# A change to a kernel

A Trainium2 kernel in raw Bass. Each change is traced through the code before it is run; then its result is given, and at the end why.

## The inputs

From the reference program:

~~~python
kernel_name = 'mk_prb_d1_jaxref_r8_58298f'
_drawn_inputs = setup_inputs
def setup_inputs(seed: int=0):
    np.random.seed(seed)
    _w = jnp.asarray
    def _L0_attn_setup():
        import jax, jax.numpy as jnp
        import numpy as np
        N_HEAD = 16
        key = jax.random.key(seed)
        k1, k2, k3, k4, k5 = jax.random.split(key, 5)
        B, T, C = (8, 256, 128)
        hs = C // N_HEAD
        return {'ids': jax.random.normal(k1, (B, T, C), dtype=jnp.float32), 'qkv_w': jax.random.normal(k2, (3 * hs, C), dtype=jnp.float32) * C ** (-0.5), 'qkv_b': jax.random.normal(k3, (3 * hs,), dtype=jnp.float32) * 0.02, 'proj_w': jax.random.normal(k4, (C, C), dtype=jnp.float32) * C ** (-0.5), 'proj_b': jax.random.normal(k5, (C,), dtype=jnp.float32) * 0.02}
    _L0_attn_in = _L0_attn_setup()
    def _L0_ffn_setup():
        import jax, jax.numpy as jnp
        import numpy as np
        B, T, D, FF, E, TOP_K = (4, 256, 128, 512, 8, 2)
        key = jax.random.key(seed)
        k0, k1, k2, k3 = jax.random.split(key, 4)
        x = jax.random.normal(k0, (B, T, D), dtype=jnp.float32)
        router_w = jax.random.normal(k1, (E, D), dtype=jnp.float32) * D ** (-0.5)
        w1 = jax.random.normal(k2, (E, D, FF), dtype=jnp.float32) * D ** (-0.5)
        w2 = jax.random.normal(k3, (E, FF, D), dtype=jnp.float32) * FF ** (-0.5)
        return {'x': x, 'router_w': router_w, 'w1': w1, 'w2': w2}
    _L0_ffn_in = _L0_ffn_setup()
    _d = {'L0_attn_ids': _L0_attn_in['ids'], 'L0_attn_qkv_w': _L0_attn_in['qkv_w'], 'L0_attn_qkv_b': _L0_attn_in['qkv_b'], 'L0_attn_proj_w': _L0_attn_in['proj_w'], 'L0_attn_proj_b': _L0_attn_in['proj_b'], 'L0_ffn_router_w': _L0_ffn_in['router_w'], 'L0_ffn_w1': _L0_ffn_in['w1'], 'L0_ffn_w2': _L0_ffn_in['w2']}
    _x0 = _d['L0_attn_ids']
    _d['L0_attn_ids'] = jax.random.normal(jax.random.fold_in(jax.random.key(seed), 1), (16, 256, 128), dtype=_x0.dtype)
    del _x0
    return _d
def setup_inputs(seed=0):
    import zlib
    import numpy as np
    out = dict(_drawn_inputs(seed))
    spreads = {}
    factors = {'L0_attn_proj_b': 198.065,
     'L0_ffn_router_w': 8.0,
     'L0_ffn_w1': 7.826,
     'L0_ffn_w2': 7.146,
     'L0_attn_qkv_b': 2.726}
    for name, (base, spread) in spreads.items():
        noise = np.random.default_rng([zlib.crc32(name.encode()), seed]).standard_normal(out[name].shape)
        drawn = base * np.exp(spread * noise) if base else spread * noise
        out[name] = jnp.asarray(drawn.astype(out[name].dtype))
    for name, factor in factors.items():
        out[name] = (out[name] * factor).astype(out[name].dtype)
    return out
~~~

## The kernel

This version passes the check below.

~~~python
from contextlib import ExitStack
import concourse.bass as bass
from concourse import mybir
ALU = mybir.AluOpType
ACT = mybir.ActivationFunctionType
AX = mybir.AxisListType
F32 = mybir.dt.float32
BF16 = mybir.dt.bfloat16
I32 = mybir.dt.int32
U32 = mybir.dt.uint32
P = 128
EPS = 1e-5
FILL = -3.0e38
class Steps:
    def __init__(self, engine, semaphore):
        self.engine, self.semaphore, self.count, self.base = engine, semaphore, 0, 0
    def end(self, instruction):
        instruction.then_inc(self.semaphore, 1)
        self.count += 1
    def settle(self):
        self.engine.wait_ge(self.semaphore, self.base + self.count)
def layer_program(nc, ids, qkv_w, qkv_b, proj_w, proj_b, router_w, w1, w2, out):
    B, T, D = ids.shape
    HS = qkv_w.shape[0] // 3
    NH = D // HS
    KROW, VROW, RROW = 32, 64, 72
    ROWS = RROW + router_w.shape[0]
    E, _, FF = w1.shape
    N = B * T
    NT = N // P
    TG = 4
    NG = NT // TG
    ITEMS = 2 * NT
    CT = ITEMS // E
    HALF = 512
    HT = HALF // P
    PLACES = 2 * N // P
    EARLY = 2 * CT
    RAMP = 16
    FC = FF // P
    BT = T // P
    PAIRS = B // 2
    assert D == P and T == 2 * P and NG == E and PAIRS == NG and B == 2 * E and CT * P == 2 * HALF and HS == 8 and E == 8
    x_rows = ids.rearrange("b t d -> (b t) d").rearrange("(i p) d -> p i d", p=P)
    out_rows = out.rearrange("b t d -> (b t) d").rearrange("(i p) d -> p i d", p=P)
    xn_dram = nc.dram_tensor("xn_scratch", [N, D], F32).ap()
    xn_rows = xn_dram.rearrange("(i p) d -> p i d", p=P)
    y_dram = nc.dram_tensor("y_scratch", [2 * N, D], F32).ap()
    y_rows = y_dram.rearrange("(k i p) d -> p k i d", k=2, p=P)
    w1_rows = w1.rearrange("e d f -> d e f")
    w2_rows = w2.rearrange("e (c p) d -> p e c d", p=P)
    with ExitStack() as ctx:
        def sb(name, shape, dt=F32):
            return ctx.enter_context(nc.sbuf_tensor(name, shape, dt))
        def sem(name):
            return ctx.enter_context(nc.semaphore(name))
        bank = [ctx.enter_context(nc.psum_tensor(f"bank{n}", [P, 512], F32)) for n in range(8)]
        turn_ps, mid_ps, y_ps, back_ps = bank[0:2], bank[2:4], bank[4:6], bank[6:8]
        x_all = sb("x_all", [P, NT, D])
        base = sb("base", [P, NT, D])
        qkv_t = sb("qkv_t", [P, N])
        logits = sb("logits", [P, NT, E])
        stats = sb("stats", [P, 2, TG, 6])
        mv = sb("mv", [P, 2, TG, 2])
        eps = sb("eps", [P, TG])
        var_eps = sb("var_eps", [P, 2, TG])
        power = sb("power", [P, TG])
        rstd = sb("rstd", [P, 2, TG])
        xn = sb("xn", [P, 2, TG, D])
        xn_t = sb("xn_t", [P, 2, TG * P])
        w_in = sb("w_in", [P, D])
        w_in_t = sb("w_in_t", [P, P])
        in_bias = sb("in_bias", [P, 1])
        proj_in = sb("proj_in", [P, D])
        proj_sum = sb("proj_sum", [P, HS])
        proj_t = sb("proj_t", [P, D])
        out_bias = sb("out_bias", [P, D])
        ident = sb("ident", [P, P])
        not_before = sb("not_before", [P, P], BF16)
        ones = sb("ones", [P, P], BF16)
        lane = sb("lane", [P, 1])
        item_tile = sb("item_tile", [P, ITEMS], BF16)
        prefer = sb("prefer", [P, E])
        best = sb("best", [P, 2, NT])
        hit = sb("hit", [P, 2, NT, E])
        hit_rank = sb("hit_rank", [P, NT])
        choice = sb("choice", [P, 2, NT, E])
        rest = sb("rest", [P, NT, E])
        chosen = sb("chosen", [P, E * NT], BF16)
        through = sb("through", [P, E * NT])
        place = sb("place", [P, E * NT])
        zeros = sb("zeros", [P, E * NT])
        pos = sb("pos", [P, ITEMS])
        pos_i = sb("pos_i", [P, ITEMS], I32)
        lo_i = sb("lo_i", [P, ITEMS], I32)
        hi_i = sb("hi_i", [P, ITEMS], I32)
        lo = sb("lo", [P, ITEMS], BF16)
        hi = sb("hi", [P, ITEMS], BF16)
        late = sb("late", [P, 2 * NT * D])
        y_in = late[:].rearrange("p (k i d) -> p k i d", k=2, i=NT)
        ramp = late[:, 0:P * ITEMS // 2].bitcast(BF16).rearrange("p (h j) -> p h j", j=ITEMS)
        lo_hot = late[:, P * ITEMS // 2:P * ITEMS].bitcast(BF16).rearrange("p (h j) -> p h j", j=ITEMS)
        hi_hot = sb("hi_hot", [P, PLACES, ITEMS], BF16)
        hi_val = sb("hi_val", [P, 2, PLACES, ITEMS], BF16)
        part = sb("part", [P, 2, PLACES])
        item = sb("item", [P, PLACES])
        second = sb("second", [P, PLACES])
        item_u = sb("item_u", [P, PLACES], U32)
        token_u = sb("token_u", [P, PLACES], U32)
        gap = sb("gap", [P, NT])
        weight = sb("weight", [P, 2, NT])
        wsum = sb("wsum", [P, NT])
        w1_s = [sb(f"w1_s{s}", [P, FF]) for s in range(2)]
        w2_s = [sb(f"w2_s{s}", [P, FC, D]) for s in range(2)]
        token_s = [sb(f"token_s{s}", [P, CT], U32) for s in range(2)]
        item_s = [sb(f"item_s{s}", [P, CT], U32) for s in range(2)]
        rows_s = [sb(f"rows_s{s}", [P, CT, D]) for s in range(2)]
        rows_t = sb("rows_t", [P, 2, HALF])
        mid = sb("mid", [P, FC, HALF])
        y_t = sb("y_t", [P, 2, HALF])
        y_s = [sb(f"y_s{s}", [P, CT, D]) for s in range(2)]
        k_s = [sb(f"k_s{s}", [P, 2 * T]) for s in range(2)]
        v_s = [sb(f"v_s{s}", [P, 2 * T]) for s in range(2)]
        vp_s = [sb(f"vp_s{s}", [P, 2 * BT, D]) for s in range(2)]
        wei_s = [[sb(f"wei_s{s}{a}", [P, 3 * P]) for a in range(2)] for s in range(2)]
        x_in = [sem(f"x_in{g}") for g in range(NG)]
        x_ready = sem("x_ready")
        w_in_zero = sem("w_in_zero")
        bias_zero = sem("bias_zero")
        w_in_in = sem("w_in_in")
        small_in = sem("small_in")
        proj_loaded = sem("proj_loaded")
        consts = sem("consts")
        pool_step = sem("pool_step")
        dve_step = sem("dve_step")
        held = sem("held")
        held_pe = sem("held_pe")
        mv_ready = sem("mv_ready")
        var_ready = sem("var_ready")
        rstd_ready = sem("rstd_ready")
        xn_ready = sem("xn_ready")
        xn_stored = [sem(f"xn_stored{s}") for s in range(2)]
        w_in_turned = sem("w_in_turned")
        w_in_ready = sem("w_in_ready")
        proj_summed = sem("proj_summed")
        proj_turned = sem("proj_turned")
        proj_ready = sem("proj_ready")
        xn_turned = sem("xn_turned")
        xn_t_ready = sem("xn_t_ready")
        logits_done = sem("logits_done")
        logits_ready = sem("logits_ready")
        qkv_done = sem("qkv_done")
        qkv_ready = sem("qkv_ready")
        kv_in = [sem(f"kv_in{s}") for s in range(2)]
        chosen_ready = sem("chosen_ready")
        counted = sem("counted")
        gap_ready = sem("gap_ready")
        gap_exp = sem("gap_exp")
        hot_ready = sem("hot_ready")
        listed = sem("listed")
        list_ready = sem("list_ready")
        w_loaded = [sem(f"w_loaded{s}") for s in range(2)]
        gathered = [[sem(f"gathered{s}{c}") for c in range(2)] for s in range(2)]
        scattered = [sem(f"scattered{s}") for s in range(2)]
        rows_turned = sem("rows_turned")
        rows_t_ready = sem("rows_t_ready")
        mid_done = sem("mid_done")
        mid_ready = sem("mid_ready")
        y_t_done = sem("y_t_done")
        y_t_ready = sem("y_t_ready")
        y_turned = sem("y_turned")
        y_ready = sem("y_ready")
        y_free = sem("y_free")
        ramp_start = sem("ramp_start")
        kv_zero = sem("kv_zero")
        proj_zero = sem("proj_zero")
        wei_done = sem("wei_done")
        wei_out = sem("wei_out")
        wei_ready = sem("wei_ready")
        vp_done = sem("vp_done")
        vp_ready = sem("vp_ready")
        att_done = sem("att_done")
        att_out = sem("att_out")
        x_added = sem("x_added")
        scaled = sem("scaled")
        weights_ready = sem("weights_ready")
        out_bias_in = sem("out_bias_in")
        combined = sem("combined")
        out_stored = sem("out_stored")
        block = ctx.enter_context(nc.Block())
        @block.sync
        def _(sp):
            for g in range(NG // 2):
                sp.dma_start(x_all[:, g * TG:(g + 1) * TG, :], x_rows[:, g * TG:(g + 1) * TG, :]).then_inc(x_in[g], 16)
            def keys_values(i, p):
                at = i * (2 * T)
                sp.dma_start(k_s[p][0:HS, :], qkv_t[KROW:KROW + HS, bass.ds(at, 2 * T)]).then_inc(kv_in[p], 16)
                sp.dma_start(v_s[p][0:HS, :], qkv_t[VROW:VROW + HS, bass.ds(at, 2 * T)]).then_inc(kv_in[p], 16)
            sp.wait_ge(kv_zero, 4)
            for s in range(2):
                sp.sem_inc(xn_stored[s], 16)
            AHEAD = 5
            for g in range(-AHEAD, NG):
                if g + AHEAD < NG:
                    sp.wait_ge(x_in[g + AHEAD], 16)
                    sp.sem_inc(x_ready, 1)
                if g >= 0:
                    sp.wait_ge(xn_ready, g + 1)
                    sp.dma_start(xn_rows[:, g * TG:(g + 1) * TG, :], xn[:, g % 2, :, :]).then_inc(xn_stored[g % 2], 16)
                if g in (3, 4):
                    sp.wait_ge(qkv_ready, g - 2)
                    keys_values(g - 3, g - 3)
            for s in range(2):
                sp.dma_start(w1_s[s][:], w1_rows[:, s, :]).then_inc(w_loaded[s], 16)
                sp.dma_start(w2_s[s][:], w2_rows[:, s, :, :]).then_inc(w_loaded[s], 16)
            sp.wait_ge(qkv_ready, NG)
            with sp.Fori(1, PAIRS // 2) as j:
                for p in range(2):
                    sp.wait_ge(vp_done, j * 2 + (p - 1))
                    keys_values(j * 2 + p, p)
            with sp.Fori(0, E // 2 - 1) as it:
                for s in range(2):
                    e = it * 2 + (2 + s)
                    sp.wait_ge(y_t_done, it * 4 + (2 + 2 * s))
                    sp.dma_start(w1_s[s][:], w1_rows[:, bass.ds(e, 1), :]).then_inc(w_loaded[s], 16)
                    sp.dma_start(w2_s[s][:], w2_rows[:, bass.ds(e, 1), :, :]).then_inc(w_loaded[s], 16)
            for s in range(2):
                sp.wait_ge(scattered[s], 16 * CT * E // 2)
            for g in range(NG):
                for k in range(2):
                    sp.dma_start(y_in[:, k, g * TG:(g + 1) * TG, :],
                                 y_rows[:, k, g * TG:(g + 1) * TG, :]).then_inc(x_in[g], 16)
            for g in range(NG):
                sp.wait_ge(combined, g + 1)
                sp.dma_start(out_rows[:, g * TG:(g + 1) * TG, :], base[:, g * TG:(g + 1) * TG, :]).then_inc(out_stored, 16)
            sp.wait_ge(out_stored, 16 * NG)
        @block.gpsimd
        def _(pool):
            step = Steps(pool, pool_step)
            nc.gpsimd.memset(w_in[:], 0.0).then_inc(w_in_zero, 1)
            nc.gpsimd.memset(in_bias[:], 0.0).then_inc(bias_zero, 1)
            nc.gpsimd.memset(power[:], -0.5)
            nc.gpsimd.memset(eps[:], EPS)
            step.end(nc.gpsimd.memset(ident[:], 0.0))
            step.settle()
            nc.gpsimd.affine_select(out=ident[:], in_=ident[:], compare_op=ALU.not_equal, fill=1.0, base=0,
                                    pattern=[[-1, P]], channel_multiplier=1).then_inc(consts, 1)
            nc.gpsimd.iota(ramp[:, 0:RAMP, :], [[1, RAMP], [0, ITEMS]], base=0, channel_multiplier=0,
                           allow_small_or_imprecise_dtypes=True).then_inc(ramp_start, 1)
            for s in range(2):
                nc.gpsimd.memset(k_s[s][:], 0.0).then_inc(kv_zero, 1)
                nc.gpsimd.memset(v_s[s][:], 0.0).then_inc(kv_zero, 1)
            nc.gpsimd.memset(proj_t[:], 0.0).then_inc(proj_zero, 1)
            with pool.Fori(0, NG // 2) as it:
                for s in range(2):
                    g = it * 2 + s
                    pool.wait_ge(mv_ready, g + 1)
                    nc.gpsimd.tensor_tensor(var_eps[:, s, :], mv[:, s, :, 1], eps[:], ALU.add).then_inc(var_ready, 1)
                    pool.wait_ge(var_ready, g + 1)
                    nc.gpsimd.tensor_tensor(rstd[:, s, :], var_eps[:, s, :], power[:], ALU.pow).then_inc(rstd_ready, 1)
            nc.gpsimd.memset(not_before[:], -1.0)
            nc.gpsimd.memset(ones[:], 1.0)
            nc.gpsimd.memset(zeros[:], 0.0)
            nc.gpsimd.iota(item_tile[:], [[1, ITEMS]], base=0, channel_multiplier=0, allow_small_or_imprecise_dtypes=True)
            nc.gpsimd.iota(lane[:], [[0, 1]], base=0, channel_multiplier=1, allow_small_or_imprecise_dtypes=True)
            step.end(nc.gpsimd.iota(prefer[:], [[-1, E]], base=E, channel_multiplier=0,
                                    allow_small_or_imprecise_dtypes=True))
            step.settle()
            nc.gpsimd.affine_select(out=not_before[:], in_=not_before[:], compare_op=ALU.is_ge, fill=0.0,
                                    base=0, pattern=[[-1, P]], channel_multiplier=1).then_inc(consts, 1)
            def mask(i, p):
                for a in range(2):
                    pool.wait_ge(wei_out, i * 2 + (a + 1))
                    pool.sem_inc(held, 1)
                    diagonal = wei_s[p][a][:].rearrange("p (b t) -> p b t", t=P)[:, 0:3:2, :]
                    nc.gpsimd.affine_select(out=diagonal, in_=diagonal, compare_op=ALU.is_ge, fill=0.0, base=0,
                                            pattern=[[0, 2], [1, P]], channel_multiplier=-1).then_inc(wei_ready, 1)
            with pool.Fori(0, PAIRS // 2 - 1) as j:
                for p in range(2):
                    mask(j * 2 + p, p)
            pool.sem_inc(y_free, 2)
            def take_tokens(e, s):
                step.end(nc.gpsimd.tensor_copy(token_s[s][:], token_u[:, bass.ds(e * CT, CT)]))
                step.settle()
                pool.sem_inc(held, 1)
            def gather(s, first=0, end=CT):
                for t in range(first, end):
                    nc.gpsimd.indirect_dma_start(
                        out=rows_s[s][:, t, :], out_offset=None, in_=xn_dram,
                        in_offset=bass.IndirectOffsetOnAxis(ap=token_s[s][:, t:t + 1], axis=0),
                    ).then_inc(gathered[s][t // HT], 16)
            def scatter(e, s):
                step.end(nc.gpsimd.tensor_copy(item_s[s][:], item_u[:, bass.ds(e * CT, CT)]))
                step.settle()
                for c in range(2):
                    pool.wait_ge(y_ready, e * 2 + (c + 3))
                    pool.sem_inc(held, 1)
                    for t in range(c * HT, (c + 1) * HT):
                        nc.gpsimd.indirect_dma_start(
                            out=y_dram, out_offset=bass.IndirectOffsetOnAxis(ap=item_s[s][:, t:t + 1], axis=0),
                            in_=y_s[s][:, t, :], in_offset=None,
                        ).then_inc(scattered[s], 16)
            pool.wait_ge(list_ready, 1)
            for s in range(2):
                pool.wait_ge(xn_stored[s], 16 * (NG // 2 + 1))
            take_tokens(0, 0)
            gather(0, 0, 3)
            mask(PAIRS - 2, 0)
            gather(0, 3, 7)
            mask(PAIRS - 1, 1)
            gather(0, 7, CT)
            take_tokens(1, 1)
            gather(1)
            pool.wait_ge(list_ready, 2)
            def exchange(e, s):
                pool.wait_ge(rows_turned, e * 2 + 2)
                take_tokens(e + 2, s)
                gather(s)
            def confirm(s, count):
                pool.wait_ge(scattered[s], count * (16 * CT))
                pool.sem_inc(y_free, 1)
            exchange(0, 0)
            scatter(0, 0)
            start = step.count
            with pool.Fori(0, (E - 4) // 2) as it:
                step.base = it * 4
                for s in (1, 0):
                    e = it * 2 + (2 - s)
                    exchange(e, s)
                    confirm(1 - s, it + 1)
                    scatter(e, s)
                assert step.count == start + 4
            step.base, step.count = 0, start + 4 * ((E - 4) // 2)
            exchange(E - 3, 1)
            confirm(0, E // 2 - 1)
            scatter(E - 3, 1)
            confirm(1, E // 2 - 1)
            scatter(E - 2, 0)
            scatter(E - 1, 1)
        @block.scalar
        def _(act):
            act.wait_ge(w_in_zero, 1)
            act.dma_start(w_in[0:HS, :], qkv_w[0:HS, :]).then_inc(w_in_in, 16)
            act.dma_start(w_in[KROW:KROW + HS, :], qkv_w[HS:2 * HS, :]).then_inc(w_in_in, 16)
            act.dma_start(w_in[VROW:VROW + HS, :], qkv_w[2 * HS:3 * HS, :]).then_inc(w_in_in, 16)
            act.dma_start(w_in[RROW:ROWS, :], router_w).then_inc(w_in_in, 16)
            for g in range(NG // 2, NG):
                act.dma_start(x_all[:, g * TG:(g + 1) * TG, :], x_rows[:, g * TG:(g + 1) * TG, :]).then_inc(x_in[g], 16)
            act.wait_ge(bias_zero, 1)
            act.dma_start(in_bias[0:HS, :], qkv_b[0:HS].unsqueeze(1)).then_inc(small_in, 16)
            act.dma_start(in_bias[KROW:KROW + HS, :], qkv_b[HS:2 * HS].unsqueeze(1)).then_inc(small_in, 16)
            act.dma_start(in_bias[VROW:VROW + HS, :], qkv_b[2 * HS:3 * HS].unsqueeze(1)).then_inc(small_in, 16)
            act.sem_inc(att_out, 2)
            def xn_t_out(g, s):
                act.wait_ge(xn_turned, g + 3)
                nc.scalar.copy(xn_t[:, s, :], turn_ps[s][:]).then_inc(xn_t_ready, 1)
            def features_out(g, s):
                act.wait_ge(logits_done, g + 1)
                nc.scalar.copy(logits[:, bass.ds(g * TG, TG), :],
                               y_ps[s][:, 0:TG * E].rearrange("p (t c) -> p t c", t=TG)).then_inc(logits_ready, 1)
                act.wait_ge(qkv_done, g + 1)
                nc.scalar.activation(qkv_t[:, bass.ds(g * (TG * P), TG * P)], mid_ps[s][:],
                                     ACT.Identity, bias=in_bias[:, 0:1]).then_inc(qkv_ready, 1)
            xn_t_out(0, 0)
            act.dma_start(proj_in[:], proj_w).then_inc(proj_loaded, 16)
            act.dma_start(out_bias[:], proj_b.unsqueeze(0).to_broadcast([P, D])).then_inc(out_bias_in, 16)
            act.wait_ge(small_in, 48)
            with act.Fori(0, NG // 2 - 1) as it:
                for s in range(2):
                    g = it * 2 + s
                    xn_t_out(g + 1, 1 - s)
                    features_out(g, s)
            xn_t_out(NG - 1, 1)
            features_out(NG - 2, 0)
            features_out(NG - 1, 1)
            act.wait_ge(proj_turned, 1)
            act.wait_ge(proj_zero, 1)
            nc.scalar.copy(proj_t[0:HS, :], back_ps[0][0:HS, 0:P]).then_inc(proj_ready, 1)
            def scores_out(i, p):
                for a in range(2):
                    act.wait_ge(wei_done, i * 2 + (a + 1))
                    nc.scalar.copy(wei_s[p][a][:], turn_ps[a][:, 0:3 * P]).then_inc(wei_out, 1)
            def values_out(i, p):
                act.wait_ge(vp_done, i + 1)
                nc.scalar.copy(vp_s[p][:].rearrange("p t d -> p (t d)"), mid_ps[p][:]).then_inc(vp_ready, 1)
            def attention_out(i, p):
                for a in range(2):
                    act.wait_ge(att_done, i * 2 + (a + 1))
                    nc.scalar.copy(base[:, bass.ds(i * (2 * BT) + a * BT, BT), :],
                                   y_ps[a][:, 0:BT * D].rearrange("p (t d) -> p t d", t=BT)).then_inc(att_out, 1)
            scores_out(0, 0)
            values_out(0, 0)
            with act.Fori(0, PAIRS // 2 - 1) as j:
                for p in range(2):
                    i = j * 2 + p
                    scores_out(i + 1, 1 - p)
                    values_out(i + 1, 1 - p)
                    attention_out(i, p)
            scores_out(PAIRS - 1, 1)
            values_out(PAIRS - 1, 1)
            attention_out(PAIRS - 2, 0)
            attention_out(PAIRS - 1, 1)
            act.wait_ge(gap_ready, 1)
            nc.scalar.activation(gap[:], gap[:], ACT.Exp).then_inc(gap_exp, 1)
            with act.Fori(0, E) as e:
                for c in range(2):
                    for f in range(FC):
                        act.wait_ge(mid_done, e * (2 * FC) + (c * FC + f + 1))
                        nc.scalar.activation(mid[:, f, :], mid_ps[f % 2][:], ACT.Gelu).then_inc(mid_ready, 1)
            act.wait_ge(weights_ready, 1)
            for g in range(NG):
                act.wait_ge(x_in[g], 48)
                for i in range(g * TG, (g + 1) * TG):
                    last = nc.scalar.activation(y_in[:, 0, i, :], y_in[:, 0, i, :], ACT.Copy, scale=weight[:, 0, i:i + 1])
                last.then_inc(scaled, 1)
        @block.vector
        def _(dve):
            step = Steps(dve, dve_step)
            def statistics(g, s):
                dve.wait_ge(x_ready, g + 1)
                for t in range(TG):
                    nc.vector.bn_stats(stats[:, s, t, :], x_all[:, bass.ds(g * TG + t, 1), :].squeeze(1))
                dve.drain()
                for t in range(TG):
                    last = nc.vector.bn_aggr(mv[:, s, t, :], stats[:, s, t, :])
                last.then_inc(mv_ready, 1)
            def normalise(g, s, it):
                dve.wait_ge(rstd_ready, g + 1)
                dve.wait_ge(xn_stored[s], it * 16 + 16)
                dve.wait_ge(xn_turned, g + 1)
                for t in range(TG):
                    last = nc.vector.tensor_scalar(xn[:, s, t, :], x_all[:, bass.ds(g * TG + t, 1), :].squeeze(1),
                                                   mv[:, s, t, 0:1], rstd[:, s, t:t + 1], ALU.subtract, ALU.mult)
                last.then_inc(xn_ready, 1)
            statistics(0, 0)
            dve.wait_ge(w_in_turned, 1)
            nc.vector.tensor_copy(w_in_t[:], mid_ps[0][:, 0:P]).then_inc(w_in_ready, 1)
            with dve.Fori(0, NG // 2 - 1) as it:
                for s in range(2):
                    g = it * 2 + s
                    statistics(g + 1, 1 - s)
                    normalise(g, s, it)
            dve.wait_ge(proj_loaded, 16)
            nc.vector.tensor_reduce(proj_sum[:], proj_in[:].rearrange("c (h d) -> c d h", h=NH), AX.X,
                                    ALU.add).then_inc(proj_summed, 1)
            statistics(NG - 1, 1)
            normalise(NG - 2, 0, NG // 2 - 1)
            normalise(NG - 1, 1, NG // 2 - 1)
            dve.wait_ge(ramp_start, 1)
            n = RAMP
            while n < P:
                step.end(nc.vector.tensor_scalar(ramp[:, n:2 * n, :], ramp[:, 0:n, :], float(n), None, ALU.add))
                step.settle()
                n *= 2
            dve.wait_ge(consts, 2)
            dve.wait_ge(logits_ready, NG)
            per_token = [P, NT, E]
            for k, left in enumerate((logits[:], rest[:])):
                step.end(nc.vector.tensor_reduce(best[:, k, :], left, AX.X, ALU.max))
                step.settle()
                step.end(nc.vector.tensor_tensor(hit[:, k, :, :], left,
                                                 best[:, k, :].unsqueeze(2).to_broadcast(per_token), ALU.is_equal))
                step.settle()
                step.end(nc.vector.tensor_tensor(hit[:, k, :, :], hit[:, k, :, :],
                                                 prefer[:].unsqueeze(1).to_broadcast(per_token), ALU.mult))
                step.settle()
                step.end(nc.vector.tensor_reduce(hit_rank[:], hit[:, k, :, :], AX.X, ALU.max))
                step.settle()
                step.end(nc.vector.tensor_tensor(choice[:, k, :, :], hit[:, k, :, :],
                                                 hit_rank[:].unsqueeze(2).to_broadcast(per_token), ALU.is_equal))
                step.settle()
                if k == 0:
                    step.end(nc.vector.scalar_tensor_tensor(rest[:], choice[:, 0, :, :], FILL, logits[:], ALU.mult,
                                                            ALU.add))
                    step.settle()
            nc.vector.tensor_tensor(chosen[:].rearrange("p (e i) -> p i e", e=E), choice[:, 0, :, :],
                                    choice[:, 1, :, :], ALU.add).then_inc(chosen_ready, 1)
            nc.vector.tensor_tensor(gap[:], best[:, 1, :], best[:, 0, :], ALU.subtract).then_inc(gap_ready, 1)
            dve.wait_ge(counted, 1)
            step.end(nc.vector.tensor_tensor_scan(through[:], back_ps[1][:, 0:NT * E], zeros[:], 0.0, ALU.add, ALU.add))
            step.settle()
            step.end(nc.vector.tensor_tensor(place[:], through[:], back_ps[0][:, 0:NT * E], ALU.add))
            step.settle()
            by_expert = place[:].rearrange("p (e i) -> p i e", e=E)
            for k in range(2):
                step.end(nc.vector.tensor_tensor(hit[:, k, :, :], choice[:, k, :, :], by_expert, ALU.mult))
            step.settle()
            step.end(nc.vector.tensor_reduce(pos[:], hit[:].rearrange("p k i e -> p (k i) e"), AX.X, ALU.add))
            step.settle()
            step.end(nc.vector.tensor_copy(pos_i[:], pos[:]))
            step.settle()
            nc.vector.tensor_scalar(lo_i[:], pos_i[:], P - 1, None, ALU.bitwise_and)
            step.end(nc.vector.tensor_scalar(hi_i[:], pos_i[:], 7, None, ALU.logical_shift_right))
            step.settle()
            nc.vector.tensor_copy(lo[:], lo_i[:])
            step.end(nc.vector.tensor_copy(hi[:], hi_i[:]))
            step.settle()
            def high_parts(a, b):
                n = b - a
                hot = hi_hot[:, a:b, :]
                step.end(nc.vector.tensor_tensor(hot, ramp[:, a:b, :], hi[:].unsqueeze(1).to_broadcast([P, n, ITEMS]),
                                                 ALU.is_equal))
                step.settle()
                nc.vector.tensor_scalar(hi_val[:, 0, a:b, :], hot, lane[:, 0:1], None, ALU.mult)
                return nc.vector.tensor_tensor(hi_val[:, 1, a:b, :], hot,
                                               item_tile[:].unsqueeze(1).to_broadcast([P, n, ITEMS]), ALU.mult)
            def list_out(a, b, ps):
                n = b - a
                step.end(nc.vector.tensor_copy(part[:, :, a:b], ps[:, 0:2 * n].rearrange("p (v h) -> p v h", v=2)))
                step.settle()
                step.end(nc.vector.scalar_tensor_tensor(item[:, a:b], part[:, 1, a:b], float(P), part[:, 0, a:b],
                                                        ALU.mult, ALU.add))
                step.settle()
                nc.vector.tensor_copy(item_u[:, a:b], item[:, a:b])
                step.end(nc.vector.tensor_scalar(second[:, a:b], item[:, a:b], float(N), -float(N), ALU.is_ge, ALU.mult))
                step.settle()
                nc.vector.tensor_tensor(token_u[:, a:b], item[:, a:b], second[:, a:b], ALU.add).then_inc(list_ready, 1)
            high_parts(0, EARLY)
            for k in range(2):
                items = slice(k * NT, (k + 1) * NT)
                nc.vector.tensor_tensor(lo_hot[:, :, items], ramp[:, :, items],
                                        lo[:, items].unsqueeze(1).to_broadcast([P, P, NT]), ALU.is_equal).then_inc(hot_ready, 1)
            dve.wait_ge(listed, 1)
            list_out(0, EARLY, back_ps[0])
            high_parts(EARLY, PLACES).then_inc(hot_ready, 1)
            dve.wait_ge(listed, 2)
            list_out(EARLY, PLACES, back_ps[1])
            dve.sem_inc(y_ready, 2)
            def rows_out(e, c):
                dve.wait_ge(rows_turned, e * 2 + (c + 1))
                nc.vector.tensor_copy(rows_t[:, c, :], turn_ps[c][:]).then_inc(rows_t_ready, 1)
            def expert(e, s, more):
                part_of_base = base[:, bass.ds(e * TG, TG), :]
                nc.vector.tensor_tensor(part_of_base, part_of_base, x_all[:, bass.ds(e * TG, TG), :],
                                        ALU.add).then_inc(x_added, 1)
                for c in range(2):
                    dve.wait_ge(y_t_done, e * 2 + (c + 1))
                    nc.vector.tensor_copy(y_t[:, c, :], y_ps[c][:]).then_inc(y_t_ready, 1)
                    if c == 1 and more:
                        rows_out(e + 1, 0)
                        rows_out(e + 1, 1)
                    if c == 1:
                        dve.wait_ge(x_added, e + 1)
                        nc.vector.tensor_tensor(part_of_base, part_of_base,
                                                out_bias[:].unsqueeze(1).to_broadcast([P, TG, D]), ALU.add)
                    dve.wait_ge(y_turned, e * 2 + (c + 1))
                    dve.wait_ge(y_free, e + 1)
                    nc.vector.tensor_copy(y_s[s][:, c * HT:(c + 1) * HT, :].rearrange("p t d -> p (t d)"),
                                          back_ps[c][:]).then_inc(y_ready, 1)
            rows_out(0, 0)
            rows_out(0, 1)
            dve.wait_ge(att_out, B + 2)
            dve.wait_ge(out_bias_in, 16)
            with dve.Fori(0, E // 2 - 1) as it:
                for s in range(2):
                    expert(it * 2 + s, s, True)
            expert(E - 2, 0, True)
            expert(E - 1, 1, False)
            dve.wait_ge(gap_exp, 1)
            step.end(nc.vector.tensor_scalar(wsum[:], gap[:], 1.0, None, ALU.add))
            step.settle()
            step.end(nc.vector.reciprocal(weight[:, 0, :], wsum[:]))
            step.settle()
            nc.vector.tensor_tensor(weight[:, 1, :], gap[:], weight[:, 0, :], ALU.mult).then_inc(weights_ready, 1)
            dve.wait_ge(weights_ready, 1)
            for g in range(NG):
                part_of_base = base[:, g * TG:(g + 1) * TG, :]
                dve.wait_ge(x_in[g], 48)
                for i in range(g * TG, (g + 1) * TG):
                    last = nc.vector.scalar_tensor_tensor(base[:, i, :], y_in[:, 1, i, :], weight[:, 1, i:i + 1],
                                                          base[:, i, :], ALU.mult, ALU.add)
                step.end(last)
                step.settle()
                dve.wait_ge(scaled, g + 1)
                nc.vector.tensor_tensor(part_of_base, part_of_base, y_in[:, 0, g * TG:(g + 1) * TG, :],
                                        ALU.add).then_inc(combined, 1)
        @block.tensor
        def _(pe):
            pe.wait_ge(consts, 1)
            def keep_busy(count):
                with pe.Fori(0, count):
                    pe.matmul(back_ps[1][:, 0:P], ident[:], ident[:], start=True, stop=True)
            keep_busy(10)
            pe.wait_ge(w_in_in, 64)
            pe.transpose(mid_ps[0][:, 0:P], w_in[:], ident[:]).then_inc(w_in_turned, 1)
            pe.sem_inc(xn_turned, 2)
            def turn_group(g, s):
                pe.wait_ge(xn_ready, g + 1)
                for t in range(TG):
                    last = pe.transpose(turn_ps[s][:, t * P:(t + 1) * P], xn[:, s, t, :], ident[:])
                last.then_inc(xn_turned, 1)
            def features(g, s):
                pe.wait_ge(xn_t_ready, g + 1)
                for t in range(TG):
                    last = pe.matmul(y_ps[s][:, t * E:(t + 1) * E], xn_t[:, s, t * P:(t + 1) * P],
                                     w_in_t[:, RROW:ROWS], start=True, stop=True)
                last.then_inc(logits_done, 1)
                pe.matmul(mid_ps[s][:], w_in_t[:], xn_t[:, s, :],
                          start=True, stop=True).then_inc(qkv_done, 1)
            keep_busy(8)
            turn_group(0, 0)
            pe.wait_ge(w_in_ready, 1)
            with pe.Fori(0, NG // 2 - 1) as it:
                for s in range(2):
                    g = it * 2 + s
                    turn_group(g + 1, 1 - s)
                    features(g, s)
            turn_group(NG - 1, 1)
            features(NG - 2, 0)
            pe.wait_ge(proj_summed, 1)
            pe.transpose(back_ps[0][0:HS, 0:P], proj_sum[:], ident[:]).then_inc(proj_turned, 1)
            features(NG - 1, 1)
            def scores(i, p, j):
                pe.wait_ge(kv_in[p], j * 32 + 32)
                for a in range(2):
                    at = i * (2 * T) + a * T
                    keys = k_s[p][:, a * T:(a + 1) * T]
                    pe.matmul(turn_ps[a][:, 0:T], keys[:, 0:P], qkv_t[:, bass.ds(at, T)], start=True, stop=True)
                    pe.matmul(turn_ps[a][:, T:T + P], keys[:, P:T], qkv_t[:, bass.ds(at + P, P)],
                              start=True, stop=True).then_inc(wei_done, 1)
            def project_values(i, p):
                for t in range(2 * BT):
                    last = pe.matmul(mid_ps[p][:, t * D:(t + 1) * D], v_s[p][:, t * P:(t + 1) * P], proj_t[:],
                                     start=True, stop=True)
                last.then_inc(vp_done, 1)
            def weigh_values(i, p):
                pe.wait_ge(vp_ready, i + 1)
                for a in range(2):
                    pe.wait_ge(wei_ready, i * 2 + (a + 1))
                    pe.wait_ge(att_out, i * 2 + (a + 1))
                    wei, values = wei_s[p][a], vp_s[p]
                    pe.matmul(y_ps[a][:, 0:D], wei[:, 0:P], values[:, a * BT, :], start=True, stop=True)
                    pe.matmul(y_ps[a][:, D:2 * D], wei[:, P:T], values[:, a * BT, :], start=True, stop=False)
                    pe.matmul(y_ps[a][:, D:2 * D], wei[:, T:T + P], values[:, a * BT + 1, :],
                              start=False, stop=True).then_inc(att_done, 1)
            def attention(i, p, j):
                pe.wait_ge(wei_out, i * 2 + 2)
                scores(i + 1, 1 - p, j + p)
                project_values(i + 1, 1 - p)
                weigh_values(i, p)
            def more_attention(first, end):
                with pe.Fori(first, end) as j:
                    for p in range(2):
                        attention(j * 2 + p, p, j)
            def list_items(a, b, ps):
                for t in range(ITEMS):
                    if a == 0 and t % NT == 0:
                        pe.wait_ge(hot_ready, t // NT + 1)
                    last = pe.matmul(ps[:, 0:2 * (b - a)], lo_hot[:, :, t], hi_val[:, :, a:b, t],
                                     start=t == 0, stop=t == ITEMS - 1)
                last.then_inc(listed, 1)
            pe.wait_ge(qkv_ready, NG)
            scores(0, 0, 0)
            pe.wait_ge(proj_ready, 1)
            project_values(0, 0)
            attention(0, 0, 0)
            pe.wait_ge(chosen_ready, 1)
            pe.matmul(back_ps[0][:, 0:NT * E], not_before[:], chosen[:], start=True, stop=True)
            pe.matmul(back_ps[1][:, 0:NT * E], ones[:], chosen[:], start=True, stop=True).then_inc(counted, 1)
            attention(1, 1, 0)
            more_attention(1, 2)
            list_items(0, EARLY, back_ps[0])
            more_attention(2, PAIRS // 2 - 1)
            pe.wait_ge(wei_out, 2 * (PAIRS - 1))
            scores(PAIRS - 1, 1, PAIRS // 2 - 1)
            project_values(PAIRS - 1, 1)
            pe.wait_ge(hot_ready, 3)
            list_items(EARLY, PLACES, back_ps[1])
            weigh_values(PAIRS - 2, 0)
            weigh_values(PAIRS - 1, 1)
            def turn_rows(e, s, c, it):
                pe.wait_ge(gathered[s][c], it * (16 * HT) + 16 * HT)
                for t in range(HT):
                    last = pe.transpose(turn_ps[c][:, t * P:(t + 1) * P], rows_s[s][:, c * HT + t, :], ident[:])
                last.then_inc(rows_turned, 1)
            def up(e, s, c):
                pe.wait_ge(rows_t_ready, e * 2 + (c + 1))
                for f in range(FC):
                    if f >= 2:
                        pe.wait_ge(mid_ready, e * (2 * FC) + (FC * c + f - 1))
                    pe.matmul(mid_ps[f % 2][:], w1_s[s][:, f * P:(f + 1) * P], rows_t[:, c, :],
                              start=True, stop=True).then_inc(mid_done, 1)
            def down(e, s, c):
                for f in range(FC):
                    pe.wait_ge(mid_ready, e * (2 * FC) + (FC * c + f + 1))
                    last = pe.matmul(y_ps[c][:], w2_s[s][:, f, :], mid[:, f, :], start=f == 0, stop=f == FC - 1)
                last.then_inc(y_t_done, 1)
            def turn_back(e, s, c):
                pe.wait_ge(y_t_ready, e * 2 + (c + 1))
                pe.wait_ge(y_ready, e * 2 + (c + 1))
                for t in range(HT):
                    last = pe.transpose(back_ps[c][:, t * P:(t + 1) * P], y_t[:, c, t * P:(t + 1) * P], ident[:])
                last.then_inc(y_turned, 1)
            def expert(e, s, it, more):
                pe.wait_ge(w_loaded[s], it * 32 + 32)
                up(e, s, 0)
                down(e, s, 0)
                up(e, s, 1)
                turn_back(e, s, 0)
                down(e, s, 1)
                if more:
                    for c in range(2):
                        turn_rows(e + 1, 1 - s, c, it + s)
                turn_back(e, s, 1)
            for c in range(2):
                turn_rows(0, 0, c, 0)
            pe.wait_ge(att_out, B + 2)
            with pe.Fori(0, E // 2 - 1) as it:
                for s in range(2):
                    expert(it * 2 + s, s, it, True)
            expert(E - 2, 0, E // 2 - 1, True)
            expert(E - 1, 1, E // 2 - 1, False)
_INS = ["L0_attn_ids", "L0_attn_qkv_w", "L0_attn_qkv_b", "L0_attn_proj_w", "L0_attn_proj_b",
        "L0_ffn_router_w", "L0_ffn_w1", "L0_ffn_w2"]
def kernel(**inputs):
    import numpy as np
    import concourse.bacc as bacc
    from concourse.bass_utils import run_bass_kernel_spmd
    nc = bacc.Bacc("TRN2", target_bir_lowering=False, num_devices=1)
    arrays, args = {}, []
    for name in _INS:
        a = np.ascontiguousarray(inputs[name])
        arrays[f"in_{name}"] = a
        args.append(nc.dram_tensor(f"in_{name}", a.shape, mybir.dt.from_np(a.dtype), kind="ExternalInput").ap())
    shape = inputs["L0_attn_ids"].shape
    result = nc.dram_tensor("out_rows", shape, F32, kind="ExternalOutput").ap()
    layer_program(nc, *args, result)
    run = run_bass_kernel_spmd(nc, [arrays], core_ids=[0])
    return run.results[0]["out_rows"]
~~~

## The check

Each version is built for the chip and then run in the instruction-level simulator with its race detector on. The run must end, and the outputs must be finite and agree with the reference within bounds. A version can fail by a data race, a semaphore race, a deadlock, NaN or inf, wrong values, a read of memory that it has not written, or a refusal by the build. The simulator fills memory that was never written with NaN and refuses most reads of bytes that still belong to an earlier tile. The race detector takes semaphore waits and drains, with what follows from them, as order. Queue order serves between TensorE's matmuls and transposes, except in the row-tile case below; on another engine it does not order a compute instruction's write after an earlier compute instruction's read, whatever the distance. It also counts as data races, when nothing orders them, two engines on one PSUM bank and 32-partition quadrant, reads included; two matmuls from different row tiles of one tiling mode into one bank and quadrant; and two Pool instructions in which different Q7 cores both read or both write the same 16 partitions, the cores being counted from each operand's start partition. A wait on an engine's compute instruction covers its earlier compute instructions. Most reads of SBUF or PSUM bytes last written under another tensor's name are refused, padding included.

## Change 1, to the kernel above

~~~diff
--- before.py
+++ after.py
@@ -40,6 +40,7 @@
     FC = FF // P
     BT = T // P
     PAIRS = B // 2
+    VECTOR_TILES = 3
     assert D == P and T == 2 * P and NG == E and PAIRS == NG and B == 2 * E and CT * P == 2 * HALF and HS == 8 and E == 8
     x_rows = ids.rearrange("b t d -> (b t) d").rearrange("(i p) d -> p i d", p=P)
     out_rows = out.rearrange("b t d -> (b t) d").rearrange("(i p) d -> p i d", p=P)
@@ -64,6 +65,7 @@
         mv = sb("mv", [P, 2, TG, 2])
         eps = sb("eps", [P, TG])
         var_eps = sb("var_eps", [P, 2, TG])
+        shift = sb("shift", [P, 2])
         power = sb("power", [P, TG])
         rstd = sb("rstd", [P, 2, TG])
         xn = sb("xn", [P, 2, TG, D])
@@ -139,6 +141,8 @@
         var_ready = sem("var_ready")
         rstd_ready = sem("rstd_ready")
         xn_ready = sem("xn_ready")
+        shift_ready = sem("shift_ready")
+        xn_last_ready = sem("xn_last_ready")
         xn_stored = [sem(f"xn_stored{s}") for s in range(2)]
         w_in_turned = sem("w_in_turned")
         w_in_ready = sem("w_in_ready")
@@ -196,7 +200,6 @@
                 at = i * (2 * T)
                 sp.dma_start(k_s[p][0:HS, :], qkv_t[KROW:KROW + HS, bass.ds(at, 2 * T)]).then_inc(kv_in[p], 16)
                 sp.dma_start(v_s[p][0:HS, :], qkv_t[VROW:VROW + HS, bass.ds(at, 2 * T)]).then_inc(kv_in[p], 16)
-            sp.wait_ge(kv_zero, 4)
             for s in range(2):
                 sp.sem_inc(xn_stored[s], 16)
             AHEAD = 5
@@ -206,7 +209,10 @@
                     sp.sem_inc(x_ready, 1)
                 if g >= 0:
                     sp.wait_ge(xn_ready, g + 1)
+                    sp.wait_ge(xn_last_ready, g + 1)
                     sp.dma_start(xn_rows[:, g * TG:(g + 1) * TG, :], xn[:, g % 2, :, :]).then_inc(xn_stored[g % 2], 16)
+                if g == 3:
+                    sp.wait_ge(kv_zero, 4)
                 if g in (3, 4):
                     sp.wait_ge(qkv_ready, g - 2)
                     keys_values(g - 3, g - 3)
@@ -258,6 +264,10 @@
                     nc.gpsimd.tensor_tensor(var_eps[:, s, :], mv[:, s, :, 1], eps[:], ALU.add).then_inc(var_ready, 1)
                     pool.wait_ge(var_ready, g + 1)
                     nc.gpsimd.tensor_tensor(rstd[:, s, :], var_eps[:, s, :], power[:], ALU.pow).then_inc(rstd_ready, 1)
+                    pool.wait_ge(rstd_ready, g + 1)
+                    pool.sem_inc(held, 1)
+                    nc.gpsimd.tensor_scalar(shift[:, s:s + 1], mv[:, s, TG - 1, 0:1], rstd[:, s, TG - 1:TG], -1.0,
+                                            ALU.mult, ALU.mult).then_inc(shift_ready, 1)
             nc.gpsimd.memset(not_before[:], -1.0)
             nc.gpsimd.memset(ones[:], 1.0)
             nc.gpsimd.memset(zeros[:], 0.0)
@@ -304,11 +314,11 @@
             for s in range(2):
                 pool.wait_ge(xn_stored[s], 16 * (NG // 2 + 1))
             take_tokens(0, 0)
-            gather(0, 0, 3)
+            gather(0, 0, 2)
             mask(PAIRS - 2, 0)
-            gather(0, 3, 7)
+            gather(0, 2, 5)
             mask(PAIRS - 1, 1)
-            gather(0, 7, CT)
+            gather(0, 5, CT)
             take_tokens(1, 1)
             gather(1)
             pool.wait_ge(list_ready, 2)
@@ -351,6 +361,13 @@
             act.dma_start(in_bias[KROW:KROW + HS, :], qkv_b[HS:2 * HS].unsqueeze(1)).then_inc(small_in, 16)
             act.dma_start(in_bias[VROW:VROW + HS, :], qkv_b[2 * HS:3 * HS].unsqueeze(1)).then_inc(small_in, 16)
             act.sem_inc(att_out, 2)
+            def normalise_last(g, s, it):
+                act.wait_ge(shift_ready, g + 1)
+                act.wait_ge(xn_stored[s], it * 16 + 16)
+                act.wait_ge(xn_turned, g + 1)
+                nc.scalar.activation(xn[:, s, TG - 1, :], x_all[:, bass.ds(g * TG + TG - 1, 1), :].squeeze(1),
+                                     ACT.Identity, bias=shift[:, s:s + 1],
+                                     scale=rstd[:, s, TG - 1:TG]).then_inc(xn_last_ready, 1)
             def xn_t_out(g, s):
                 act.wait_ge(xn_turned, g + 3)
                 nc.scalar.copy(xn_t[:, s, :], turn_ps[s][:]).then_inc(xn_t_ready, 1)
@@ -361,7 +378,9 @@
                 act.wait_ge(qkv_done, g + 1)
                 nc.scalar.activation(qkv_t[:, bass.ds(g * (TG * P), TG * P)], mid_ps[s][:],
                                      ACT.Identity, bias=in_bias[:, 0:1]).then_inc(qkv_ready, 1)
+            normalise_last(0, 0, 0)
             xn_t_out(0, 0)
+            normalise_last(1, 1, 0)
             act.dma_start(proj_in[:], proj_w).then_inc(proj_loaded, 16)
             act.dma_start(out_bias[:], proj_b.unsqueeze(0).to_broadcast([P, D])).then_inc(out_bias_in, 16)
             act.wait_ge(small_in, 48)
@@ -369,6 +388,7 @@
                 for s in range(2):
                     g = it * 2 + s
                     xn_t_out(g + 1, 1 - s)
+                    normalise_last(g + 2, s, it + 1)
                     features_out(g, s)
             xn_t_out(NG - 1, 1)
             features_out(NG - 2, 0)
@@ -428,7 +448,7 @@
                 dve.wait_ge(rstd_ready, g + 1)
                 dve.wait_ge(xn_stored[s], it * 16 + 16)
                 dve.wait_ge(xn_turned, g + 1)
-                for t in range(TG):
+                for t in range(VECTOR_TILES):
                     last = nc.vector.tensor_scalar(xn[:, s, t, :], x_all[:, bass.ds(g * TG + t, 1), :].squeeze(1),
                                                    mv[:, s, t, 0:1], rstd[:, s, t:t + 1], ALU.subtract, ALU.mult)
                 last.then_inc(xn_ready, 1)
@@ -586,6 +606,7 @@
             pe.sem_inc(xn_turned, 2)
             def turn_group(g, s):
                 pe.wait_ge(xn_ready, g + 1)
+                pe.wait_ge(xn_last_ready, g + 1)
                 for t in range(TG):
                     last = pe.transpose(turn_ps[s][:, t * P:(t + 1) * P], xn[:, s, t, :], ident[:])
                 last.then_inc(xn_turned, 1)
@@ -597,7 +618,7 @@
                 last.then_inc(logits_done, 1)
                 pe.matmul(mid_ps[s][:], w_in_t[:], xn_t[:, s, :],
                           start=True, stop=True).then_inc(qkv_done, 1)
-            keep_busy(8)
+            keep_busy(12)
             turn_group(0, 0)
             pe.wait_ge(w_in_ready, 1)
             with pe.Fori(0, NG // 2 - 1) as it:
@@ -661,12 +682,9 @@
             more_attention(1, 2)
             list_items(0, EARLY, back_ps[0])
             more_attention(2, PAIRS // 2 - 1)
-            pe.wait_ge(wei_out, 2 * (PAIRS - 1))
-            scores(PAIRS - 1, 1, PAIRS // 2 - 1)
-            project_values(PAIRS - 1, 1)
+            attention(PAIRS - 2, 0, PAIRS // 2 - 1)
             pe.wait_ge(hot_ready, 3)
             list_items(EARLY, PLACES, back_ps[1])
-            weigh_values(PAIRS - 2, 0)
             weigh_values(PAIRS - 1, 1)
             def turn_rows(e, s, c, it):
                 pe.wait_ge(gathered[s][c], it * (16 * HT) + 16 * HT)
~~~

### Trace

1. The hunks in order:
- `VECTOR_TILES = 3`: a constant.
- `shift` [P, 2] F32: 8 bytes per partition.
- Semaphores `shift_ready` and `xn_last_ready`.
- SP: `wait_ge(kv_zero, 4)` moves from the start to g == 3. The xn store also waits for `xn_last_ready`.
- Pool loop: an added `tensor_scalar` reads `mv[:, s, 3, 0:1]` and `rstd[:, s, 3:4]`, and writes `shift[:, s:s+1]`.
- Pool: the gather splits 3/7 become 2/5.
- ACT: `normalise_last` reads `shift`, `rstd` and `x_all`, and writes `xn[:, s, 3, :]`. It is called for groups 0, 1 and, in the loop, g + 2.
- DVE: `normalise` writes three tiles instead of four.
- PE: `turn_group` waits for `xn_last_ready`; `keep_busy(12)` replaces 8.
- PE: the tail becomes `attention(PAIRS-2, 0, ...)`, so `weigh_values(6, 0)` comes before the second list.

2. Moved `kv_zero` wait. The first DMA into `k_s` and `v_s` is `keys_values(0, 0)` at g = 3, after the new wait for 4. Pool's four memsets precede its group loop, so the wait is met. What else did the old position protect? The `xn_stored` increments and the stores touch neither buffer. The line `if g == 3: sp.wait_ge(kv_zero, 4)` closes the question.

3. Coverage of group numbers. The ACT calls are 0, 1, then g + 2 for g = 0..5, which gives 2..7. That is eight increments of `xn_last_ready`, matching `g + 1` up to 8 in SP and PE. In the loop, `normalise_last(g + 2, s, it + 1)` has slot (g + 2) % 2 = s. For g = 0 it wants `xn_stored[0]` >= 32, which is the initial 16 plus the store of group 0. For g = 5 (it = 2, s = 1) it wants 64: 16 plus groups 1, 3 and 5. The counts agree.

4. Can ACT, PE and SP lock up? `normalise_last(2)` needs store 0, which needs `xn_ready` 1 and `xn_last_ready` 1, both already produced. It also needs `xn_turned` >= 3, and the preceding `xn_t_out(1)` waited for 4. SP between stores 3 and 4 wants `qkv_ready` 1. `features_out(0)` supplies it after `normalise_last(2)`, which needs only store 0. SP after store 4 wants `qkv_ready` 2, from `features_out(1)` after `normalise_last(3)`, which needs store 1. The prologue's `normalise_last(1)` follows `xn_t_out(0)`, which needs `turn_group(0)`, and that needs only group 0. No cycle.

5. Legality of the new operands. Pool's operands are all SBUF, with [P, 1] fp32 scalars. ACT's scale and bias are [P, 1] SBUF operands, which the Trainium skill's "ScalarE: Activation LUTs" allows. The arithmetic is rstd·x + (−mean·rstd), the same value as (x − mean)·rstd. `shift` is written before `shift_ready` is raised and read after it.

6. Reads of `rstd` on Pool: `pool.wait_ge(rstd_ready, g + 1)` stands between the `pow` that writes and the new read. That read-after-write is ordered.

7. Write-after-read on `mv`. DVE `statistics(g + 2)` rewrites `mv[:, s, t, :]`, the slot of group g. What held it before? Pool's `var_eps` read of `mv` preceded the `pow` that raises `rstd_ready`, and `normalise(g)`, which waits for `rstd_ready >= g + 1`, precedes `statistics(g + 2)` on DVE. Now Pool reads `mv[:, s, 3, 0:1]` again after that `pow`. Does anything make DVE wait for this later read?

By hand, DVE runs: statistics(0); statistics(1), normalise(0) [rstd_ready 1, xn_stored[0] 16, xn_turned 1]; statistics(2) [x_ready 3]. The value 16 comes from SP's initial increment and `xn_turned` starts at 2 from PE's `sem_inc`. `x_ready` reaches 5 with no waits other than `x_in`. None of these follows Pool's shift instruction of group 0. `rstd_ready` 2 would cover it, yet DVE waits for that in `normalise(1)`, after `statistics(2)`. So DVE's `bn_aggr` into `mv[:, 0, 3, :]` and Pool's read of `mv[:, 0, 3, 0:1]` are unordered.

8. Write-after-read on `rstd` and `shift` against ACT. Pool writes both for group g + 2 after `mv_ready >= g + 3`. Before, the reader of `rstd` for group g was DVE's `normalise(g)`, ahead of that `mv_ready`. Now ACT reads `rstd[:, s, 3:4]` and `shift[:, s:s+1]` too. Is ACT's read covered by some chain?

Take g = 1. Pool at group 3 waits for `mv_ready` 4, raised by statistics(3). Ahead of it DVE ran normalise(1), with waits `rstd_ready` 2, `xn_stored[1]` 16 and `xn_turned` 2, all met without ACT. `x_ready` 4 is among the five free ones. So Pool may write `rstd[:, 1, :]` for group 3 with no ACT instruction finished.

ACT's `normalise_last(1)` sits behind `xn_t_out(0)`, which waits for `xn_turned` 3. That needs PE's transpose of group 0 after 22 `keep_busy` matmuls and the weight transpose. ACT may well read late and take group 3's statistics.

9. A later trip, g = 3: Pool writes group 5 after `mv_ready` 6, after normalise(3). That waits for `xn_turned` 4, meaning `turn_group(1)` done, and `xn_stored[1]` 32, the store of group 1. Both cover `normalise_last(1)` through `xn_last_ready` 2. Group 3's ACT read is not covered. `x_ready` 6 follows store 0 only. The gap is thus two groups wide on each trip, for `rstd` and `shift` alike. No Pool wait names `xn_last_ready`.

10. `xn` itself: ACT's write of slot s waits for the store and the turn of group g − 2, the same values DVE uses, so its slot reuse is ordered. DVE and ACT write different tiles of a group. SP and PE wait for both semaphores.

11. Gather splits: 0..2, 2..5, 5..8 still cover the eight tiles once, and `gathered[0][t // HT]` gets four increments per half. Mask order is unchanged.

12. PE tail: `attention(6, 0, 3)` waits for `wei_out` 14, runs scores(7, 1, 3) with `kv_in[1]` 128, project_values(7, 1), then weigh_values(6, 0). The removed `wait_ge(wei_out, 2 * (PAIRS - 1))` is the same 14. weigh_values(6) needs `wei_ready` 14, from Pool's mask(6) after `list_ready` 1, which needs only `listed` 1, raised earlier on PE. No cycle; `hot_ready` 3 does not depend on `attention(6, 0, 3)`.

13. Forecast: the run should neither stop nor be refused. The small buffers of the normalise stage lost their reuse protection: `mv` between Pool's shift read and DVE's next statistics, and `rstd` and `shift` between ACT's read and Pool's writes two groups on. These pairs lack an ordering chain from the first groups, so a data race ranks first. Wrong statistics on the fourth tile would be a consequence of the same gap.

Verdict before the run: it fails with a data race (chance of passing: 6 in 100).

### Result

The version failed with a data race.

~~~text
RaceCondition: Single-core race (core 0)
WRITE(mv) without proper synchronization with prior op READ(mv) which is Pool instruction #20, but this WRITE is only synchronized with Pool instructions through #19.
Prior Instruction I-257 :  PL TensorScalarPtr out=[dt.float32@shift_set:[[2, 128], [1, 1]]] in=[dt.float32@mv_set+6:[[16, 128], [1, 1]], dt.float32@rstd_set+3:[[8, 128], [1, 1]], -1] op0=AluOpType.mult reverse0=False op1=AluOpType.mult reverse1=False apply_transpose=False is_tensor_scalar_addr=False is_scalar_tensor_tensor=False is_tensor_tensor_scan=False negate_second_output=False  update:S[shift_ready]++1
Current Instruction I-1222 : DVE BNStatsAggregate out=[dt.float32@mv_set+6:[[16, 128], [1, 2]]] in=[dt.float32@stats_set+18:[[48, 128], [1, 6]]]  update:S[mv_ready]++1
~~~

## Trying a fix

Step 7: Pool #20 is the `shift` instruction reading `mv+6`, DVE's `bn_aggr` rewrites it, and #19 is the `pow` behind `rstd_ready`. DVE must wait for `shift_ready`. Steps 8 and 9 name the hidden pair: Pool must wait for `xn_last_ready` before reusing `rstd` and `shift`.

~~~diff
--- before.py
+++ after.py
@@ -269,4 +269,5 @@
                     nc.gpsimd.tensor_scalar(shift[:, s:s + 1], mv[:, s, TG - 1, 0:1], rstd[:, s, TG - 1:TG], -1.0,
                                             ALU.mult, ALU.mult).then_inc(shift_ready, 1)
+                    pool.wait_ge(xn_last_ready, g)
             nc.gpsimd.memset(not_before[:], -1.0)
             nc.gpsimd.memset(ones[:], 1.0)
@@ -446,5 +447,5 @@
                 last.then_inc(mv_ready, 1)
             def normalise(g, s, it):
-                dve.wait_ge(rstd_ready, g + 1)
+                dve.wait_ge(shift_ready, g + 1)
                 dve.wait_ge(xn_stored[s], it * 16 + 16)
                 dve.wait_ge(xn_turned, g + 1)
~~~

`normalise(g)` now follows Pool's last reads of `mv` and `rstd` for group g, and precedes `statistics(g + 2)`. Pool ends group g with ACT's reads through group g - 1 finished, which group g + 1 needs; the first count is 0. The new waits point to earlier groups, so no cycle appears: ACT's group g - 1 needs only `shift` of that group and earlier turns and stores. A hidden fault in the reordered tail remains the main risk. Chance of passing: 88 in 100.

The patched version passed the check.

The pass bears out the reported `mv` pair. The patch cures it with real order; the Pool wait for `rstd` and `shift` was not tested alone, and the patched version was not run on a chip. "The new waits point to earlier groups" is false: DVE's is for group g itself. "needs only" is too: `normalise_last` also queues behind `features_out`. `normalise` gives up overlap with Pool's shift; a wait for `shift_ready` after its last tile, with `rstd_ready` kept at its start, would keep it.

## Why change 1 failed

The deciding rule comes from the check: order between engines comes from waits and drains and what follows from them, and a wait on an engine's compute instruction covers that instruction and its earlier compute instructions, not later ones. Before the change `rstd_ready` protected `mv`, and Pool's wait for `mv_ready`, which covers DVE's earlier `normalise`, protected `rstd`. The new `shift` read of `mv` comes after the `pow` that raises `rstd_ready`, so that wait does not cover it. A second reading engine needs its own chain to the next writer.

The Trainium skill's "Trainium Architecture — The Big Picture" calls unsynchronised access to the same memory by independent engines a real hazard. A chip could therefore compute wrong statistics for the fourth tile, depending on timing (not run).

The trace in hindsight. Step 7 decided it and reached the reported pair. Step 8's "the five free ones" should be six: SP increments at g = 0 before waiting for `xn_ready`. Step 9's "`x_ready` 6 follows store 0 only" is false: 6 precedes that store, and 7 is the first after it. Step 8's "all met without ACT" and "with no ACT instruction finished" are also false: PE raises `xn_turned` to 2 only after `pe.wait_ge(w_in_in, 64)`, which needs the four `w_in` loads that ACT issues. Those loads come before every `normalise_last`, so they cover no ACT read of `rstd` or `shift`. All of these leave the race standing. Step 4's "needs only store 0" holds of the stores alone: `normalise_last(2)` also waits for `shift_ready` 3, which adds no cycle. The result settles the `mv` pair. The `rstd` and `shift` pairs of steps 8 and 9 are not named by the message, but they follow from the code, and the patched version orders them by the Pool wait.

To carry over. When an instruction that reads a reused slot is added after the one whose semaphore released that slot, check that the slot's next writer is ordered after the new reader, by waits or drains and what follows from them. When a second engine starts reading the slot, check its reads against that writer too.
